# A change to a kernel

A Trainium2 kernel in Tile. Each change is traced through the code before it is run; then its result is given, and at the end why.

## The inputs

From the reference program:

~~~python
kernel_name = 'mk_xattn_seq_d1_seqx_r2_879c67'
_drawn_inputs = setup_inputs
def setup_inputs(seed: int=0):
    np.random.seed(seed)
    _w = jnp.asarray
    def _rec_inputs():
        import jax
        import jax.numpy as jnp
        _rk = jax.random.key(seed)
        x = 7.22e-05 + 1 * jax.random.normal(jax.random.fold_in(_rk, 1), (32, 256, 1024), jnp.float32)
        _lenS = 256 - jax.random.randint(jax.random.fold_in(_rk, 7), (32,), 0, max(1, 256 // 4) + 1, jnp.int32)
        _lenS2 = 256 - jax.random.randint(jax.random.fold_in(_rk, 8), (32,), 0, max(1, 256 // 4) + 1, jnp.int32)
        _ctx_2048P = jax.random.normal(jax.random.fold_in(_rk, 11), (32, 16, 1024), jnp.float32)
        _ctx_2048c = jax.random.dirichlet(jax.random.fold_in(_rk, 511), 0.3 * jnp.ones((16,), jnp.float32), (32, 256))
        _ctx_2048t = jnp.einsum('bsk,bkd->bsd', _ctx_2048c, _ctx_2048P)
        _ctx_2048t = _ctx_2048t * jax.lax.rsqrt(jnp.mean(jnp.square(_ctx_2048t)) + 1e-12) * 0.953939
        ctx_2048 = 4.13588e-05 + 0.999923 * (_ctx_2048t + 0.3 * jax.random.normal(jax.random.fold_in(_rk, 611), (32, 256, 1024), jnp.float32))
        return (x, ctx_2048)
    x, ctx_2048 = _rec_inputs()
    def _L0_xattn_setup():
        import jax, jax.numpy as jnp
        import numpy as np
        B, C, N = (8, 256, 1024)
        key = jax.random.key(seed)
        ks = jax.random.split(key, 7)
        s = 1.0 / np.sqrt(C)
        return {'x': jax.random.normal(ks[0], (B, C, N), dtype=jnp.float32), 'y': jax.random.normal(ks[1], (B, C, N), dtype=jnp.float32), 'w_qk': jax.random.normal(ks[2], (C, C), dtype=jnp.float32) * s, 'w_v': jax.random.normal(ks[3], (C, C), dtype=jnp.float32) * s, 'b_v': jax.random.normal(ks[4], (C,), dtype=jnp.float32) * s, 'w_t': jax.random.normal(ks[5], (C, C), dtype=jnp.float32) * s, 'b_t': jax.random.normal(ks[6], (C,), dtype=jnp.float32) * s}
    _L0_xattn_all = _L0_xattn_setup()
    _L0_xattn_in = {k: v for k, v in _L0_xattn_all.items() if k in ('w_qk', 'w_v', 'b_v', 'w_t', 'b_t')}
    del _L0_xattn_all
    return {'x': x, 'ctx_2048': ctx_2048, 'L0_xattn_w_qk': _L0_xattn_in['w_qk'], 'L0_xattn_w_v': _L0_xattn_in['w_v'], 'L0_xattn_b_v': _L0_xattn_in['b_v'], 'L0_xattn_w_t': _L0_xattn_in['w_t'], 'L0_xattn_b_t': _L0_xattn_in['b_t']}
def setup_inputs(seed=0):
    import zlib
    import numpy as np
    out = dict(_drawn_inputs(seed))
    spreads = {}
    factors = {}
    for name, (base, spread) in spreads.items():
        noise = np.random.default_rng([zlib.crc32(name.encode()), seed]).standard_normal(out[name].shape)
        drawn = base * np.exp(spread * noise) if base else spread * noise
        out[name] = jnp.asarray(drawn.astype(out[name].dtype))
    for name, factor in factors.items():
        out[name] = (out[name] * factor).astype(out[name].dtype)
    return out
~~~

## The kernel

This version passes the check below.

~~~python
from contextlib import ExitStack, nullcontext
import concourse.bass as bass
import concourse.tile as tile
from concourse import mybir
from concourse.bass import ts
from concourse.masks import make_identity
from concourse._compat import with_exitstack
F32 = mybir.dt.float32
AF = mybir.ActivationFunctionType
ALU = mybir.AluOpType
AX = mybir.AxisListType
@with_exitstack
def kernel_body(
    ctx: ExitStack,
    tc: tile.TileContext,
    x: bass.AP,
    y: bass.AP,
    w_qk: bass.AP,
    w_v: bass.AP,
    b_v: bass.AP,
    w_t: bass.AP,
    b_t: bass.AP,
    out: bass.AP,
):
    nc = tc.nc
    B, C, N = x.shape
    P = 128
    KC = C // P
    NT = N // P
    MB = 512
    MH = N // MB
    HT = NT // 2
    EPS = 1e-7
    G32 = 32
    NG = P // G32
    NB = N // G32
    BIG = 3.0e38
    const = ctx.enter_context(tc.tile_pool(name="const", bufs=1))
    xp = ctx.enter_context(tc.tile_pool(name="xp", bufs=2))
    yp = ctx.enter_context(tc.tile_pool(name="yp", bufs=1))
    ps_m = ctx.enter_context(tc.tile_pool(name="ps_m", bufs=8, space=bass.MemoryType.PSUM))
    class InOrder:
        def __init__(self, engine):
            self.engine = engine
            self.last = None
        def __getattr__(self, name):
            def call(*args, **kwargs):
                behind = nullcontext() if self.last is None else tc.issue_after(self.last.ins)
                with behind:
                    self.last = getattr(self.engine, name)(*args, **kwargs)
                return self.last
            return call
    pe, dve, act, pool = (InOrder(g) for g in (nc.tensor, nc.vector, nc.scalar, nc.gpsimd))
    def bank(name):
        return ps_m.tile([P, MB], F32, tag="m", name=name)
    loaded = {}
    def load(tag, b, pieces=1):
        from_, p = (x, xp) if tag == "x" else (y, yp)
        to = p.tile([P, KC, N], F32, tag=tag, name=f"{tag}_{b}")
        from_ = from_[b].rearrange("(k p) n -> p k n", p=P)
        W = KC // pieces
        for j in range(pieces):
            nc.sync.dma_start(to[:, ts(j, W)], from_[:, ts(j, W)])
        loaded[tag, b] = to
    def quarters(from_):
        return from_.rearrange("(k p) (h n) -> p k h n", p=P, h=MH)
    def corners(from_):
        q = quarters(from_)[:, 0, 0, :]
        return bass.AP(
            tensor=q.tensor, offset=q.offset, ap=[q.ap[0], [P * N + MB, 2], q.ap[-1]]
        )
    def accumulate(into, from_):
        return pool.dma_start(into, from_, accum_op=ALU.add)
    ep = ctx.enter_context(tc.tile_pool(name="ep", bufs=1))
    scratch = ep.tile([P, 3, HT, MB], F32, tag="et", name="scratch").rearrange(
        "p j t m -> p (j t) m"
    )
    def room(j):
        return scratch[:, j, : KC * C].rearrange("p (k c) -> p k c", k=KC)
    wqk, wv, wt = room(0), room(1), room(2)
    ident = scratch[:, 3, :P]
    bv = scratch[:, 4, :KC].rearrange("p (k o) -> p k o", o=1)
    bt = const.tile([P, KC, 1], F32, name="bt")
    nbt = const.tile([P, KC, 1], F32, name="nbt")
    uc = const.tile([P, 1, C], F32, name="uc")
    nc.sync.dma_start(wqk, w_qk.rearrange("(k p) c -> p k c", p=P))
    load("x", 0, KC)
    nc.sync.dma_start(wt, w_t.rearrange("(k p) c -> p k c", p=P))
    nc.sync.dma_start(bv, b_v.rearrange("(k p o) -> p k o", p=P, o=1))
    nc.sync.dma_start(wv, w_v.rearrange("(k p) c -> p k c", p=P))
    nc.sync.dma_start(bt, b_t.rearrange("(k p o) -> p k o", p=P, o=1))
    load("y", 0)
    zeros = const.tile([P, MB], F32, name="zeros")
    few = const.tile([P, P], F32, name="few")
    dve.memset(few, 0.0)
    dve.memset(zeros, 0.0)
    parts = const.tile([P, NB, NG + 1], F32, name="parts")
    dve.memset(parts[:, :, NG], EPS)
    idle = bank("idle")
    for _ in range(8):
        pe.matmul(idle[:, :P], few, few, start=True, stop=True)
    make_identity(nc, ident)
    def lefts(name, ps, sign=1.0):
        w = const.tile([P, KC, C], F32, name=name)
        for k in range(KC):
            act.mul(w[:, k, :], ps[k][:, :C], sign)
        sums = const.tile([P, 4, P], F32, name=f"{name}s")
        s1, s2, s3, s4 = (sums[:, j] for j in range(4))
        def stt(out_, block, factor, other, op):
            dve.scalar_tensor_tensor(out_, block, factor * sign, other, ALU.mult, op)
        p11, p12, p21 = ps[0][:, :P], ps[1][:, :P], ps[0][:, P:C]
        a11, a12, a21, a22 = w[:, 0, :P], w[:, 1, :P], w[:, 0, P:], w[:, 1, P:]
        stt(s1, p21, 1.0, a22, ALU.subtract)
        stt(s3, p11, 1.0, a21, ALU.subtract)
        stt(s2, p11, -1.0, s1, ALU.add)
        stt(s4, p12, 1.0, s2, ALU.add)
        return w, (a11, a12, s4, a22, s1, s2, s3)
    pg = [bank(f"pg_{i}") for i in range(KC)]
    for i in range(KC):
        for k in range(KC):
            pe.matmul(
                pg[i][:, :C], wqk[:, k, ts(i, P)], wqk[:, k, :], start=(k == 0), stop=(k == KC - 1)
            )
    _, g_left = lefts("g", pg, -1.0)
    def turned_weights():
        pt = [bank(f"pt_{i}") for i in range(KC)]
        for i in range(KC):
            for k in range(KC):
                pe.transpose(pt[i][:, ts(k, P)], wt[:, k, ts(i, P)], ident)
        return lefts("wtT", pt)
    def value_weights(wtT):
        pw = [bank(f"pw_{i}") for i in range(KC)]
        for i in range(KC):
            for k in range(KC):
                pe.matmul(
                    pw[i][:, :C], wv[:, k, ts(i, P)], wtT[:, k, :], start=(k == 0), stop=(k == KC - 1)
                )
        return lefts("wvtT", pw, -1.0)[1]
    bvb = scratch[:, 6, : KC * P].rearrange("p (k c) -> p k c", k=KC)
    def spread_bias():
        for k in range(KC):
            act.activation(bvb[:, k, :], few, AF.Identity, bias=bv[:, k, :], scale=1.0)
    def value_bias(wtT):
        pb = bank("pb")
        for k in range(KC):
            pe.matmul(
                pb[:, :C], bvb[:, k, :], wtT[:, k, :], start=(k == 0), stop=(k == KC - 1)
            )
        act.mul(uc[:, 0, :], pb[:, :C], -1.0)
        act.mul(nbt[:, :, 0], bt[:, :, 0], -1.0)
    up = ctx.enter_context(tc.tile_pool(name="up", bufs=2))
    one = ctx.enter_context(tc.tile_pool(name="one", bufs=1))
    cp = ctx.enter_context(tc.tile_pool(name="cp", bufs=2))
    sp = ctx.enter_context(tc.tile_pool(name="sp", bufs=4))
    def temp(tag, name):
        return cp.tile([P, MB], F32, tag=tag, name=name)
    def matmul(into, lhs, rhs, onto=False):
        pe.matmul(into, lhs, rhs, start=not onto, stop=True, skip_group_check=onto)
    def summed(tag, b):
        p = up if tag == "x" else one
        s = p.tile([P, 4, MB], F32, tag=f"{tag}s", name=f"{tag}s_{b}")
        t1, t3, t4, t2 = (s[:, j] for j in range(4))
        to = loaded[tag, b]
        b11, b12 = to[:, 0, ts(0, MB)], to[:, 0, ts(1, MB)]
        b21, b22 = to[:, 1, ts(0, MB)], to[:, 1, ts(1, MB)]
        if b == 0:
            pool.tensor_tensor(t1, b11, b12, ALU.add)
            pool.tensor_tensor(t2, b22, t1, ALU.add)
            pool.tensor_tensor(t3, b12, b22, ALU.add)
            pool.tensor_tensor(t4, b21, t2, ALU.add)
            steps = []
        else:
            from_ = (x if tag == "x" else y)[b]
            q = quarters(from_)
            nc.sync.dma_start(s[:, :2], q[:, 0, 1:2, :].to_broadcast([P, 2, MB]))
            nc.sync.dma_start(s[:, 2:], q[:, 1])
            steps = [
                lambda: accumulate(s[:, :2], corners(from_)),
                lambda: accumulate(s[:, 2:], s[:, 0:1].to_broadcast([P, 2, MB])),
                lambda: accumulate(t4, q[:, 1, 1]),
            ]
        return (b11, b21, b22, t4, t1, t2, t3), steps
    class Seven:
        def __init__(self, name, b):
            self.name = name
            self.b = b
        def bank(self, j):
            return bank(f"p{self.name}{j}_{self.b}")
        def kept(self, p, tag):
            s = temp(tag, f"{self.name}{tag}_{self.b}")
            act.copy(s, p)
            return s
        def p1(self):
            self.one = self.bank(1)
            self.product(self.one, 1)
            self.p1s = self.kept(self.one, "p1s")
        def p5(self):
            self.two = self.bank(5)
            self.product(self.two, 5)
            self.p5s = self.kept(self.two, "p5s")
        def p2(self):
            self.three = self.bank(2)
            self.product(self.three, 2)
        def p6(self):
            self.product(self.one, 6, True)
            self.w = self.kept(self.one, "w")
        def p3(self):
            self.product(self.two, 3, True)
        def p7(self):
            self.product(self.one, 7, True)
        def p4(self):
            self.product(self.one, 4, True)
        def c11(self):
            self.combine(0, 0, self.three, self.p1s, ALU.add)
        def c12(self):
            self.combine(0, 1, self.two, self.w, ALU.subtract)
        def c22(self):
            self.combine(1, 1, self.p5s, self.one, ALU.subtract)
    class Keys(Seven):
        def __init__(self, b, xr):
            super().__init__("g", b)
            self.xr = xr
            self.gx = one.tile([P, KC, N], F32, tag="gx", name=f"gx_{b}")
        def product(self, into, j, onto=False):
            matmul(into, g_left[j - 1], self.xr[j - 1], onto)
        def block(self, i, h):
            return self.gx[:, i, ts(h, MB)]
        def combine(self, i, h, in0, in1, op):
            dve.tensor_tensor(self.block(i, h), in0, in1, op)
        def c21(self):
            act.copy(self.block(1, 0), self.one)
        def factors(self):
            a11, a12, a21, a22 = (self.block(i, h) for h, i in ((0, 0), (0, 1), (1, 0), (1, 1)))
            gt = one.tile([P, 4, MB], F32, tag="gt", name=f"gt_{self.b}")
            s1, s2, s3, s4 = (gt[:, j] for j in range(4))
            pool.tensor_tensor(s1, a21, a22, ALU.subtract)
            pool.tensor_tensor(s2, s1, a11, ALU.subtract)
            steps = [
                lambda: pool.tensor_tensor(s4, s2, a12, ALU.add),
                lambda: pool.tensor_tensor(s3, a11, a21, ALU.subtract),
            ]
            return (a11, a12, s4, a22, s1, s2, s3), steps
    class Values(Seven):
        def __init__(self, b, xr):
            super().__init__("u", b)
            self.xr = xr
            self.ut = up.tile([P, NT, C], F32, tag="ut", name=f"ut_{b}")
        def product(self, into, j, onto=False):
            for t in range(HT):
                pe.matmul(
                    into[:, ts(t, P)],
                    self.xr[j - 1][:, ts(t, P)],
                    u_left[j - 1],
                    start=(t == 0 and not onto),
                    stop=(t == HT - 1),
                    skip_group_check=True,
                )
        def tiles(self, p):
            return p.rearrange("p (t c) -> p t c", t=HT)
        def block(self, i, h):
            return self.ut[:, h * HT : h * HT + HT, ts(i, P)]
        def combine(self, i, h, in0, in1, op):
            dve.tensor_tensor(self.block(i, h), self.tiles(in0), self.tiles(in1), op)
        def c21(self):
            act.copy(self.block(1, 0), self.tiles(self.one))
        def bias(self):
            accumulate(self.ut, uc.to_broadcast([P, NT, C]))
        def factors(self):
            us = up.tile([P, 4, HT, P], F32, tag="us", name=f"us_{self.b}")
            s1, s2, s3, s4 = (us[:, j] for j in range(4))
            a11, a12, a21, a22 = (self.block(i, h) for i in range(2) for h in range(2))
            steps = [
                lambda: pool.tensor_tensor(s1, a21, a22, ALU.add),
                lambda: pool.tensor_tensor(s2, s1, a11, ALU.subtract),
                lambda: pool.tensor_tensor(s3, a11, a21, ALU.subtract),
                lambda: pool.tensor_tensor(s4, a12, s2, ALU.subtract),
            ]
            return (a11, a12, s4, a22, s1, s2, s3), steps
    class Energy(Seven):
        def __init__(self, b, t, lhs, rhs):
            super().__init__("e", f"{b}_{t}")
            self.t = t
            self.lhs, self.rhs = lhs, rhs
            self.ends = {}
        def product(self, into, j, onto=False):
            matmul(into, self.rhs[j - 1][:, ts(self.t, P)], self.lhs[j - 1], onto)
        def combine(self, i, h, in0, in1, op):
            n = h * HT + self.t
            nm = sp.tile([P, 1], F32, tag=f"nm{i}", name=f"nm_{self.b}_{h}_{i}")
            dve.tensor_tensor_reduce(
                out=e[:, n, ts(i, MB)],
                in0=in0 if h == 0 else in1,
                in1=in1 if h == 0 else in0,
                scale=1.0,
                scalar=self.ends.get(h, BIG if h == 0 else -BIG),
                op0=op,
                op1=ALU.min if h == 0 else ALU.max,
                accum_out=nm,
            )
            if (i, h) == (1, 1):
                bias = sp.tile([P, 1], F32, tag="bias", name=f"bias_{self.b}")
                dve.tensor_scalar(bias, nm, -1.0, None, ALU.mult)
                nm = bias
            self.ends[h] = nm
        def c21(self):
            self.combine(1, 0, self.one, zeros, ALU.add)
        def exp(self, h):
            n = h * HT + self.t
            rs = sp.tile([P, 1], F32, tag="rs", name=f"rs_{self.b}_{h}")
            act.activation(
                e[:, n, :], e[:, n, :], AF.Exp, bias=self.ends[h], scale=2.0 * h - 1.0, accum_out=rs
            )
            self.rs = rs
        def scale(self, h):
            n = h * HT + self.t
            ri = sp.tile([P, 1], F32, tag=f"ri{n}", name=f"ri_{self.b}_{h}")
            dve.reciprocal(ri, self.rs)
            scales[n] = ri
        def share(self, h):
            n = h * HT + self.t
            self.scale(h)
            dve.scalar_tensor_tensor(acc, e[:, n, :], scales[n], acc, ALU.mult, ALU.add)
    class Attention(Seven):
        def __init__(self, b, xr, ur):
            super().__init__("o", b)
            self.xr, self.ur = xr, ur
            self.left = []
            et = ep.tile([P, 3, HT, MB], F32, tag="et", name=f"et_{b}")
            self.b11, self.b12 = e[:, :HT, ts(0, MB)], e[:, :HT, ts(1, MB)]
            self.b21, self.b22 = e[:, HT:, ts(0, MB)], e[:, HT:, ts(1, MB)]
            self.t1, self.t2, self.t4 = (et[:, j] for j in range(3))
            self.t3 = self.t1
            self.er = self.b11, self.b21, self.b22, self.t4, self.t1, self.t2, self.t3
        def normal(self, half, h, part=None):
            tiles = range(half * HT, half * HT + HT)
            for n in tiles if part is None else tiles[2 * part : 2 * part + 2]:
                cols = e[:, n, ts(h, MB)]
                dve.scalar_tensor_tensor(
                    cols, cols, scales[n], rc[:, ts(h, MB)], ALU.mult, ALU.mult
                )
        def mix(self, out_, in0, in1, op, part=None):
            for j in range(HT // 2) if part is None else (part,):
                two = ts(j, 2)
                dve.tensor_tensor(out_[:, two], in0[:, two], in1[:, two], op)
        def xpart(self, into, j, onto=False):
            pe.matmul(
                into, t_left[j - 1], self.xr[j - 1], start=not onto, stop=False, skip_group_check=True
            )
        def epart(self, into, j, tiles=range(HT)):
            for t in tiles:
                pe.matmul(
                    into,
                    self.ur[j - 1][:, t],
                    self.er[j - 1][:, t],
                    start=False,
                    stop=(t == HT - 1),
                    skip_group_check=True,
                )
        def biased(self, p, tag, bias):
            s = temp(tag, f"o{tag}_{self.b}")
            act.activation(s, p, AF.Identity, bias=bias, scale=1.0)
            return s
        def store(self, i, h, ot):
            nc.sync.dma_start(out[self.b, ts(i, P), ts(h, MB)], ot)
        def combine(self, i, h, in0, in1, op):
            z = temp("z", f"z_{self.b}_{i}_{h}")
            dve.tensor_tensor(z, in0, in1, op)
            self.left.append((i, h, z))
        def put(self):
            i, h, z = self.left.pop(0)
            xt = loaded["x", self.b]
            dve.scalar_tensor_tensor(z, z, 0.0, xt[:, i, ts(h, MB)], ALU.max, ALU.add)
            self.store(i, h, z)
        def c21(self):
            z = temp("z", f"z_{self.b}_1_0")
            act.activation(z, self.one, AF.Relu, bias=bt[:, 1, :], scale=1.0)
            dve.tensor_tensor(z, z, loaded["x", self.b][:, 1, ts(0, MB)], ALU.add)
            self.store(1, 0, z)
        def begin(self):
            self.one, self.two, self.three = self.bank(1), self.bank(5), self.bank(2)
            self.xpart(self.one, 1)
            self.xpart(self.two, 5)
            self.xpart(self.three, 2)
        def run(self, u, before=None):
            self.normal(0, 0)
            self.normal(1, 0)
            for j in range(HT // 2):
                self.normal(0, 1, j)
                self.mix(self.t1, self.b11, self.b12, ALU.add, j)
            if u:
                u.c22()
            if before:
                before.put()
                before.c21()
            self.normal(1, 1)
            self.mix(self.t2, self.t1, self.b22, ALU.subtract)
            self.epart(self.one, 1)
            self.p1s = self.biased(self.one, "p1s", bt[:, 0, :])
            self.epart(self.three, 2)
            self.epart(self.two, 5)
            self.p5s = self.biased(self.two, "p5s", bt[:, 1, :])
            self.xpart(self.one, 6, True)
            if u:
                u.p4()
                u.c21()
                u.c11()
                u.c12()
            self.c11()
            self.put()
            self.xpart(self.two, 3, True)
            self.epart(self.two, 3, (0, 1))
            self.epart(self.one, 6)
            self.w = self.biased(self.one, "w", nbt[:, 0, :])
            self.mix(self.t3, self.b12, self.b22, ALU.subtract)
            self.mix(self.t4, self.b21, self.t2, ALU.subtract)
            self.epart(self.two, 3, (2,))
            if u:
                self.epart(self.two, 3, (3,))
                self.c12()
        def end(self):
            self.xpart(self.one, 4, True)
            self.epart(self.one, 4)
        def finish(self):
            xb = temp("op1s", f"xb_{self.b}")
            act.activation(
                xb, loaded["x", self.b][:, 1, ts(0, MB)], AF.Identity, bias=bt[:, 1, :], scale=1.0
            )
            self.xpart(self.one, 7, True)
            self.epart(self.one, 7)
            self.epart(self.two, 3, (3,))
            self.c22()
            self.put()
            self.c12()
            self.put()
            self.end()
            z = temp("z", f"z_{self.b}_1_0")
            dve.scalar_tensor_tensor(z, self.one, nbt[:, 1, :], xb, ALU.max, ALU.add)
            self.store(1, 0, z)
    def columns(b):
        dve.tensor_reduce(
            parts[:, :, 0],
            acc.rearrange("p (j r) -> p j r", r=G32),
            AX.X,
            ALU.add,
            apply_transpose=True,
        )
    def moved(out_, in_):
        dve.tensor_reduce(out_, in_.unsqueeze(2), AX.X, ALU.add)
    def inverse(b):
        sc = one.tile([P, NB, 1], F32, tag="sc", name=f"sc_{b}")
        s = sc[:, :, 0]
        for a in range(1, NG):
            moved(parts[:G32, :, a], parts[ts(a, G32), :, 0])
        dve.tensor_reduce(s[:G32], parts[:G32], AX.X, ALU.add)
        dve.reciprocal(s[:G32], s[:G32])
        moved(s[G32 : 2 * G32], s[:G32])
        moved(s[2 * G32 :], s[: 2 * G32])
        rc = one.tile([P, NB, G32], F32, tag="rc", name=f"rc_{b}")
        dve.transpose(rc.rearrange("p j r -> p (j r)"), sc.to_broadcast([P, NB, G32]))
        return rc.rearrange("p j r -> p (j r)")
    scales = {}
    load("x", 1)
    xr, _ = summed("x", 0)
    g = Keys(0, xr)
    g.p1()
    g.p5()
    g.p2()
    g.c11()
    g.p6()
    wtT, t_left = turned_weights()
    spread_bias()
    g.p3()
    g.c12()
    g.p7()
    g.c22()
    u_left = value_weights(wtT)
    g.p4()
    g.c21()
    rhs, _ = summed("y", 0)
    lhs, gsteps = g.factors()
    for step in gsteps:
        step()
    gsteps = []
    xn, xsteps = summed("x", 1)
    xsteps[0]()
    u = Values(0, xr)
    u.p1()
    u.p5()
    value_bias(wtT)
    u.p2()
    u.c11()
    u.p6()
    u.p3()
    u.c12()
    u.p7()
    u.c22()
    before = None
    for b in range(B):
        more = b + 1 < B
        pair = []
        for t in range(HT):
            now = Energy(b, t, lhs, rhs)
            pair.append(now)
            now.p1()
            if t > 0:
                pair[t - 1].exp(1)
            now.p5()
            if t == 0:
                if b == 0:
                    u.p4()
                    u.c21()
                    u.bias()
                    xsteps[1]()
                    xsteps[2]()
                elif more:
                    before.end()
                    before.c21()
                    load("x", b + 1)
                e = ep.tile([P, NT, N], F32, tag="e", name=f"e_{b}")
                acc = one.tile([P, N], F32, tag="acc", name=f"acc_{b}")
                ur, usteps = u.factors()
                for step in usteps[:1] + gsteps + usteps[1:]:
                    step()
            if t > 1:
                pair[t - 2].share(0)
            if t == 0:
                now.p6()
            now.p2()
            now.c11()
            if t == 1:
                pair[0].scale(1)
            if t > 1:
                pair[t - 1].share(1)
            if t > 0:
                now.p6()
            if t == 1:
                act.activation(acc, e[:, HT, :], AF.Copy, scale=scales[HT])
            if t > 0:
                pair[t - 1].p4()
                pair[t - 1].c21()
                pair[t - 1].exp(0)
            now.p3()
            now.c12()
            now.p7()
            now.c22()
            if more and b > 0:
                if t == 0:
                    xn, xsteps = summed("x", b + 1)
                else:
                    xsteps[t - 1]()
        last = pair[-1]
        if more:
            g = Keys(b + 1, xn)
            g.p1()
        last.exp(1)
        if more:
            g.p5()
        else:
            before.xpart(before.one, 7, True)
        pair[2].share(0)
        last.p4()
        last.c21()
        last.share(1)
        if more:
            load("y", b + 1)
            rhs, ysteps = summed("y", b + 1)
            g.p6()
        else:
            before.epart(before.one, 7)
        last.exp(0)
        if more:
            g.p2()
            g.c11()
            g.p3()
        else:
            now = Attention(b, xr, ur)
            now.begin()
        last.share(0)
        columns(b)
        if more:
            g.p7()
            g.c12()
            g.c22()
            un = Values(b + 1, xn)
            un.p1()
            un.p5()
            un.p2()
            un.p6()
        else:
            before.c22()
        rc = inverse(b)
        if more:
            un.p3()
            g.p4()
            g.c21()
            un.p7()
            lhs, gsteps = g.factors()
        if more:
            now = Attention(b, xr, ur)
            now.begin()
            ysteps[0]()
            now.run(un)
            if b + 2 < B:
                now.xpart(now.one, 7, True)
                now.epart(now.one, 7)
                now.c22()
                now.put()
            now.put()
            ysteps[1]()
            un.bias()
            ysteps[2]()
            before = now
            xr, u = xn, un
        else:
            before.end()
            now.run(None, before)
            now.finish()
_INS = [
    "x", "ctx_2048", "L0_xattn_w_qk", "L0_xattn_w_v", "L0_xattn_b_v", "L0_xattn_w_t", "L0_xattn_b_t",
]
_OUTS = [((32, 256, 1024), "float32")]
def kernel(**inputs):
    import numpy as _np
    import concourse.bacc as _bacc
    import concourse.tile as _tile
    from concourse import mybir as _mybir
    from concourse.bass_utils import run_bass_kernel_spmd as _run
    nc = _bacc.Bacc("TRN2", target_bir_lowering=False, num_devices=1)
    arrays, args = {}, []
    for name in _INS:
        a = _np.ascontiguousarray(inputs[name])
        arrays[f"in_{name}_dram"] = a
        args.append(nc.dram_tensor(f"in_{name}_dram", a.shape, _mybir.dt.from_np(a.dtype), kind="ExternalInput").ap())
    for i, (shape, dtype) in enumerate(_OUTS):
        dt = _mybir.dt.from_np(_np.dtype(dtype))
        args.append(nc.dram_tensor(f"out_{i}_dram", shape, dt, kind="ExternalOutput").ap())
    with _tile.TileContext(nc) as tc:
        kernel_body(tc, *args)
    r = _run(nc, [arrays], core_ids=[0])
    got = tuple(r.results[0][f"out_{i}_dram"] for i in range(len(_OUTS)))
    return got[0]
~~~

## The check

Each version is built for the chip and then run in the instruction-level simulator with its race detector on. The run must end, and the outputs must be finite and agree with the reference within bounds. A version can fail by a data race, a semaphore race, a deadlock, NaN or inf, wrong values, a read of memory that it has not written, or a refusal by the build. The simulator fills memory that was never written with NaN and refuses most reads of bytes that still belong to an earlier tile. Tile gives a tile its slot at its first write; tiles of one tag take their slots in the order in which the code first writes them, while other ready work may be reordered; a deadlock over slots is found when the kernel is built.

## Change 1, to the kernel above

~~~diff
--- before.py
+++ after.py
@@ -391,13 +391,16 @@
                 u.c22()
             if before:
                 before.put()
-                before.c21()
             self.normal(1, 1)
             self.mix(self.t2, self.t1, self.b22, ALU.subtract)
             self.epart(self.one, 1)
             self.p1s = self.biased(self.one, "p1s", bt[:, 0, :])
             self.epart(self.three, 2)
-            self.epart(self.two, 5)
+            self.epart(self.two, 5, (0, 1))
+            if before:
+                before.epart(before.one, 4, (3,))
+                before.c21()
+            self.epart(self.two, 5, (2, 3))
             self.p5s = self.biased(self.two, "p5s", bt[:, 1, :])
             self.xpart(self.one, 6, True)
             if u:
@@ -417,9 +420,9 @@
             if u:
                 self.epart(self.two, 3, (3,))
                 self.c12()
-        def end(self):
+        def end(self, tiles=range(HT)):
             self.xpart(self.one, 4, True)
-            self.epart(self.one, 4)
+            self.epart(self.one, 4, tiles)
         def finish(self):
             xb = temp("op1s", f"xb_{self.b}")
             act.activation(
@@ -519,7 +522,8 @@
                 e = ep.tile([P, NT, N], F32, tag="e", name=f"e_{b}")
                 acc = one.tile([P, N], F32, tag="acc", name=f"acc_{b}")
                 ur, usteps = u.factors()
-                for step in usteps[:1] + gsteps + usteps[1:]:
+                first = 1 if more else 0
+                for step in usteps[:first] + gsteps + usteps[first:]:
                     step()
             if t > 1:
                 pair[t - 2].share(0)
@@ -612,7 +616,7 @@
             before = now
             xr, u = xn, un
         else:
-            before.end()
+            before.end((0, 1, 2))
             now.run(None, before)
             now.finish()
 _INS = [
~~~

### Trace

1. The hunks in order.
 - `run`, DVE/ACT part: `before.c21()` no longer follows `before.put()`. It touches bank `before.one`, temp tag `z`, and `loaded["x", 30]`.
 - `run`, PE part: `self.epart(self.two, 5)` becomes tiles `(0, 1)`, then, if `before`, `before.epart(before.one, 4, (3,))` and `before.c21()`, then tiles `(2, 3)`. It touches banks `two` and `before.one`, and pool tag `et`.
 - `end`: takes `tiles`, default `range(HT)`.
 - Energy step order: `first = 1 if more else 0`, so the pool order of `usteps` and `gsteps` changes on the last trip.
 - Tail: `before.end((0, 1, 2))` on the last trip.

2. Shapes. `x.shape` is (32, 256, 1024), so B = 32, C = 256, N = 1024, KC = 2, NT = 8, MH = 2, HT = 4. The last trip is b = 31, `more` is False, and `before` is Attention(30).

3. Step-order hunk. For b = 0..30, `first` is 1 and the list is unchanged: `usteps[:1] + gsteps + usteps[1:]`. For b = 31 it is `[] + gsteps + usteps`. `gsteps` writes gt's s4 and s3 from s2, a12, a11 and a21. s1 and s2 were written inside `g.factors()`. `usteps` writes `us` s1, s2, s3, s4 in their old relative order. Neither group reads the other's output: gt comes from `gx`, us from `ut`. All six run on the pool engine and Tile supplies the waits. Every step still runs exactly once, so values are kept.

4. `end` with its default. Its other callers are `before.end()` for middle trips at t == 0 and `self.end()` in `finish`. Both get all four tiles, as before.

5. Split of product 5, for the 31 trips with `before=None`. The PE stream is t = 0, 1, then 2, 3, all with `start=False`, and `stop=(t == HT - 1)` is true at 3 only. The instructions are the same in the same order, so nothing changes when b < 31.

6. Accumulation of product 4 on the last trip. `end((0, 1, 2))` issues `xpart(self.one, 4, True)` with `start=False`, then tiles 0..2 with `start=False, stop=False`. Tile 3 comes later with `stop=True`. Does another matmul clear the bank's bits in between? Attention(31) holds its own banks from `begin`, where `start=True` clears only its own banks; the PSUM page of the Trainium skill limits the clearing to the bank and quadrants written. `run(None, before)` requests no new bank. The sum in `before.one` would be complete at tile 3, and `before.c21()` comes after it in the text. Numerically the split is sound.

7. Put list. After b = 30, `run` leaves c12 in `left`, and the single `now.put()` takes it (b + 2 < B is False). On b = 31 `before.c22()` adds one entry and `before.put()` in `run` takes it. This is untouched by the moved `c21`.

8. What does the moved `before.epart(before.one, 4, (3,))` read? Index 3 of `er` is `self.t4`, which is `et[:, 2]` of `et_30`. Index 3 of `ur` is a22, a block of `ut_30`. So `et_30` now has a reader inside `run` of Attention(31).

9. Slots of `et`. `ep` is `tc.tile_pool(name="ep", bufs=1)`, and the tile is `ep.tile([P, 3, HT, MB], F32, tag="et", ...)`. There is one slot. `et_31` gets it at its first write and must wait for the release of `et_30`, which depends on all of that tile's accessors, now including the tile-3 matmul.

10. Where is the first write of `et_31`? In `run`, after `normal(0, 0)` and `normal(1, 0)`, which write `e`, the loop j = 0 issues `self.mix(self.t1, self.b11, self.b12, ALU.add, j)`. This writes `et_31[:, 0, 0:2]` on DVE. The write stands ahead of the moved matmul in the text, but that alone closes no cycle, since another engine could run ahead. The question is whether PE can reach `before.epart(..., (3,))` without `et_31`.

11. The PE stream in `run` on b = 31:
 - `epart(self.one, 1)` reads `er[0]` = b11, in `e`.
 - `epart(self.three, 2)` reads `er[1]` = b21, in `e`.
 - `epart(self.two, 5, (0, 1))` reads `er[4]` = `self.t1`, in `et_31`, tiles 0 and 1.
 - `before.epart(before.one, 4, (3,))` reads `et_30`.
 The first two need no `et_31`. The third needs exactly what the j = 0 mix writes.

12. Can the scheduler take the fourth before the third? `pe` is `InOrder(nc.tensor)`: each call is made inside `tc.issue_after(self.last.ins)`, which adds an edge from the preceding PE instruction to this one. So the tile-3 matmul stays behind tiles 0 and 1 of product 5.

13. The chain closes:
 - the mix into `et_31[:, 0, 0:2]` waits for the slot, thus for the release of `et_30`;
 - that release waits for `before.epart(before.one, 4, (3,))`;
 - that matmul is behind `epart(self.two, 5, (0, 1))` on PE;
 - which reads t1, thus waits for the mix.
 Four edges make a cycle. In the passing version `before.end()` with all four tiles stood before `now.run`, so the last reader of `et_30` came before any instruction that needs `et_31`; that placement is what the hunk breaks.

14. Could `et_31` take some other storage? `ep` holds tags `e` and `et`, each with one slot of its own. The initial `scratch` has the same tag `et` and was released long before. No second slot exists.

15. Remaining place: the moved `before.c21()`. It writes a `z` temp (bufs=2) after the one from `before.put()`. ACT now issues `self.p1s` before this Relu, and p1s needs only product 1. On DVE the add follows `normal(1, 1)` and the t2 mix. The moved Relu and its DVE add lie behind the same mix and add no separate fault. Operands stay legal: ACT reads PSUM and writes SBUF, DVE has SBUF inputs.

16. Weighing. The numerics, the accumulation flags and the pool order hold. The cycle over the single `et` slot on trip b = 31 does not depend on timing, because both DVE and PE orders are pinned and the release cannot precede its reader. It would be met while the kernel is being built, before any value exists. The forecast is a deadlock over slots.

Verdict before the run: it deadlocks (chance of passing: 3 in 100).

### Result

The version deadlocked.

~~~text
DeadlockException: Deadlock detected!
Tile et_31_10670 (needed by I-10707, InstTensorTensor from kernel.py::50) is waiting for a slot of tag 'et' of pool 'ep' (bufs=1); all of that tag's slots are held by et_30_10436.
If the tiles on a line above must be live at the same time, raise bufs= for their tag or give some of them another tag.
  line 641, in kernel: with _tile.TileContext(nc) as tc:
~~~

## Trying a fix

Step 13 found it, resting on steps 10 to 12: `et_31_10670` is wanted by I-10707, the first `mix` into `t1`, while `et_30_10436` holds the only slot (bufs=1) until its tile-3 matmul, which `InOrder` keeps behind product 5. That matmul must precede product 5's first tile.

~~~diff
--- before.py
+++ after.py
@@ -397,8 +397,8 @@
             self.p1s = self.biased(self.one, "p1s", bt[:, 0, :])
             self.epart(self.three, 2)
-            self.epart(self.two, 5, (0, 1))
             if before:
                 before.epart(before.one, 4, (3,))
                 before.c21()
+            self.epart(self.two, 5, (0, 1))
             self.epart(self.two, 5, (2, 3))
             self.p5s = self.biased(self.two, "p5s", bt[:, 1, :])
~~~

On PE only products 1 and 2 now stand before the last reader of `et_30`; they read `b11` and `b21`, which `normal(0, 0)` and `normal(1, 0)` finish ahead of the first mix. The slot can then pass on. No bank or temp is added, and sums keep their order. The remaining risk is that the mix is still traced before that reader, so the scheduler must run PE ahead of the waiting DVE. Chance of passing: 88 in 100.

The patched version passed the check.

The pass confirms that the slot can change hands although the mix stands before the old tile's last reader in the text; the patched version was not run on a chip. The patch cures the fault for the check. It gives up the place of tile 3 of product 4 inside product 5, whose two calls now follow each other directly. Issuing all four tiles before `now.run`, through `before.end()`, would also clear the cycle.

## Why change 1 failed

The deciding rule comes from the code's `bufs=1` and `tc.issue_after`, together with the check's stated rule that a tile takes its slot at its first write. Before the change, `before.end()` issued all four tiles of product 4 ahead of `now.run`, so every reader of the old tile preceded any PE work that needs its successor. The message confirms the holder and the waiter, but does not print the PE edges.

On a chip. The build stops while the instructions are being ordered, so no program exists and nothing reaches a chip.

The trace in hindsight. The forecast before the first run was right. Steps 9 to 13 decided it: one `et` slot, the first write by the mix, the PE order and the four-edge cycle. The counts and indices in steps 2, 5, 8 and 11 hold: B = 32, 31 trips with `before=None`, `er[3]` = `t4`, `er[4]` = `t1`.

The patched version keeps the order `usteps[:first] + gsteps + usteps[first:]`, the split accumulation of step 6 and the late `before.c21()` of step 15, moved ahead of product 5, and it passes. That supports those steps for the check.

To carry over. When a read of an old tile is moved later in an engine's pinned order, check whether any instruction now ahead of it on that engine needs, directly or through work on another engine, the later tile of the same tag that waits for the old tile's slot. With `bufs=1` that is the next tile of the tag.
